# Starting the first expert row loads before the last unit's scatters, with an extra partial row count and moved PE warm-up work

A Trainium2 kernel in raw Bass, reviewed for correctness before it was run.

## The reference

~~~python
import numpy as np
import jax
import jax.numpy as jnp
def _softmax(x, axis=-1):
    return jax.nn.softmax(x, axis=axis)
def _gelu(x):
    return jax.nn.gelu(x, approximate=True)
def _silu(x):
    return jax.nn.silu(x)
def _sigmoid(x):
    return jax.nn.sigmoid(x)
def _layernorm(x, axis=-1, eps=1e-05):
    m = jnp.mean(x, axis=axis, keepdims=True)
    v = jnp.var(x, axis=axis, keepdims=True)
    return (x - m) / jnp.sqrt(v + eps)
def _scatter_add(tgt, idx, src, axis=0):
    return tgt.at[idx].add(src)
def _segment_sum(src, seg, n):
    return jax.ops.segment_sum(src, seg, n)
kernel_name = 'mk_metaformer_d1_conv_nhwc512_r4_fe1062'
def setup_inputs(seed: int=0):
    np.random.seed(seed)
    _w = jnp.asarray
    def _rec_inputs():
        import jax
        import jax.numpy as jnp
        _gk = jax.random.key(seed)
        x = -0.000125 + 0.9999 * jax.random.normal(jax.random.fold_in(_gk, 1), (16, 16, 16, 128), jnp.float32)
        return x
    x = _rec_inputs()
    def _L0_conv_setup():
        import jax, jax.numpy as jnp
        import numpy as np
        B, H, W, C = (16, 16, 16, 128)
        DIM, VDIM = (64, 64)
        key = jax.random.key(seed)
        ks = jax.random.split(key, 5)
        s = 0.02
        return {'x': jax.random.normal(ks[0], (B, H, W, C), jnp.float32), 'Wq': jax.random.normal(ks[1], (C, DIM), jnp.float32) * s, 'bq': jnp.zeros((DIM,), jnp.float32), 'Wk': jax.random.normal(ks[2], (C, VDIM), jnp.float32) * s, 'bk': jnp.zeros((VDIM,), jnp.float32), 'Wv': jax.random.normal(ks[3], (C, VDIM), jnp.float32) * s, 'bv': jnp.zeros((VDIM,), jnp.float32), 'Wr': jax.random.normal(ks[4], (DIM, C), jnp.float32) * s, 'br': jnp.zeros((C,), jnp.float32)}
    _L0_conv_all = _L0_conv_setup()
    _L0_conv_in = {k: v for k, v in _L0_conv_all.items() if k in ('Wq', 'bq', 'Wk', 'bk', 'Wv', 'bv', 'Wr', 'br')}
    del _L0_conv_all
    def _L0_ffn_setup():
        import jax, jax.numpy as jnp
        import numpy as np
        NUM_EXPERTS = 8
        TOP_K = 2
        key = jax.random.key(seed)
        ks = jax.random.split(key, 6)
        B, S, D, F, E = (2, 512, 128, 384, NUM_EXPERTS)
        scale = 0.02
        return {'x': jax.random.normal(ks[0], (B, S, D), dtype=jnp.float32), 'Wg': jax.random.normal(ks[1], (D, E), dtype=jnp.float32) * scale, 'W1': jax.random.normal(ks[2], (E, D, F), dtype=jnp.float32) * scale, 'W2': jax.random.normal(ks[3], (E, F, D), dtype=jnp.float32) * scale, 'W3': jax.random.normal(ks[4], (E, D, F), dtype=jnp.float32) * scale, 'b3': jax.random.normal(ks[5], (E, F), dtype=jnp.float32) * scale}
    _L0_ffn_all = _L0_ffn_setup()
    _L0_ffn_in = {k: v for k, v in _L0_ffn_all.items() if k in ('Wg', 'W1', 'W2', 'W3', 'b3')}
    del _L0_ffn_all
    return {'x': x, 'L0_conv_Wq': _L0_conv_in['Wq'], 'L0_conv_bq': _L0_conv_in['bq'], 'L0_conv_Wk': _L0_conv_in['Wk'], 'L0_conv_bk': _L0_conv_in['bk'], 'L0_conv_Wv': _L0_conv_in['Wv'], 'L0_conv_bv': _L0_conv_in['bv'], 'L0_conv_Wr': _L0_conv_in['Wr'], 'L0_conv_br': _L0_conv_in['br'], 'L0_ffn_Wg': _L0_ffn_in['Wg'], 'L0_ffn_W1': _L0_ffn_in['W1'], 'L0_ffn_W2': _L0_ffn_in['W2'], 'L0_ffn_W3': _L0_ffn_in['W3'], 'L0_ffn_b3': _L0_ffn_in['b3']}
def reference(x, L0_conv_Wq, L0_conv_bq, L0_conv_Wk, L0_conv_bk, L0_conv_Wv, L0_conv_bv, L0_conv_Wr, L0_conv_br, L0_ffn_Wg, L0_ffn_W1, L0_ffn_W2, L0_ffn_W3, L0_ffn_b3):
    import jax
    import jax.numpy as jnp
    def _L0_conv_ref(x, Wq, bq, Wk, bk, Wv, bv, Wr, br):
        import jax, jax.numpy as jnp
        import numpy as np
        B, H, W, C = (16, 16, 16, 128)
        DIM, VDIM = (64, 64)
        b, h, w, c = x.shape
        n = h * w
        q = (x @ Wq + bq).reshape(b, n, -1)
        k = (x @ Wk + bk).reshape(b, n, -1)
        v = (x @ Wv + bv).reshape(b, n, -1)
        attention_maps = jax.nn.softmax(k, axis=1)
        attention_vectors = jax.nn.softmax(v, axis=1)
        global_descriptors = jnp.einsum('bnd,bnv->bvd', q, attention_maps)
        out = jnp.einsum('bvd,bnv->bnd', global_descriptors, attention_vectors)
        out = out.reshape(b, h, w, -1)
        return out @ Wr + br
    def _L0_ffn_ref(x, Wg, W1, W2, W3, b3):
        import jax, jax.numpy as jnp
        import numpy as np
        NUM_EXPERTS = 8
        TOP_K = 2
        logits = jnp.einsum('bsd,de->bse', x, Wg)
        top_logits, top_idx = jax.lax.top_k(logits, TOP_K)
        top_w = jax.nn.softmax(top_logits, axis=-1)
        onehot = jax.nn.one_hot(top_idx, NUM_EXPERTS, dtype=x.dtype)
        C = jnp.sum(onehot * top_w[..., None], axis=-2)
        h = jnp.einsum('bsd,edf->bsef', x, W1)
        g = jnp.einsum('bsd,edf->bsef', x, W3) + b3
        act = jax.nn.silu(h) * g
        out = jnp.einsum('bse,bsef,efd->bsd', C, act, W2)
        return out
    def _gn(v, G=32, eps=1e-05):
        B_, H_, W_, C_ = v.shape
        g = v.reshape(B_, H_, W_, G, C_ // G)
        m = jnp.mean(g, axis=(1, 2, 4), keepdims=True)
        s = jnp.var(g, axis=(1, 2, 4), keepdims=True)
        return ((g - m) / jnp.sqrt(s + eps)).reshape(v.shape)
    def _ln_c(v, eps=1e-06):
        m = jnp.mean(v, axis=-1, keepdims=True)
        s = jnp.var(v, axis=-1, keepdims=True)
        return (v - m) / jnp.sqrt(s + eps)
    def _ln_t(v, eps=1e-05):
        m = jnp.mean(v, axis=-1, keepdims=True)
        s = jnp.var(v, axis=-1, keepdims=True)
        return (v - m) / jnp.sqrt(s + eps)
    def _to_tokens(v):
        B_, H_, W_, C_ = v.shape
        return v.reshape(B_, H_ * W_, C_)
    def _from_tokens(t, like):
        return t.reshape(like.shape)
    x = x + _L0_conv_ref(_ln_c(x), L0_conv_Wq, L0_conv_bq, L0_conv_Wk, L0_conv_bk, L0_conv_Wv, L0_conv_bv, L0_conv_Wr, L0_conv_br)
    t = _to_tokens(x)
    t = t + _L0_ffn_ref(_ln_t(t), L0_ffn_Wg, L0_ffn_W1, L0_ffn_W2, L0_ffn_W3, L0_ffn_b3)
    x = _from_tokens(t, x)
    return x
_drawn_inputs = setup_inputs
def setup_inputs(seed=0):
    import zlib
    import numpy as np
    out = dict(_drawn_inputs(seed))
    spreads = {'L0_conv_bq': (0.0, 0.8),
     'L0_conv_bk': (0.0, 0.8),
     'L0_conv_bv': (0.0, 0.8),
     'L0_conv_br': (0.0, 0.1)}
    factors = {'L0_conv_Wq': 8.0,
     'L0_conv_Wk': 8.0,
     'L0_conv_Wv': 8.0,
     'L0_conv_Wr': 8.0,
     'L0_ffn_Wg': 8.0,
     'L0_ffn_W1': 7.884,
     'L0_ffn_W2': 7.832,
     'L0_ffn_W3': 7.863,
     'L0_ffn_b3': 8.0}
    for name, (base, spread) in spreads.items():
        noise = np.random.default_rng([zlib.crc32(name.encode()), seed]).standard_normal(out[name].shape)
        drawn = base * np.exp(spread * noise) if base else spread * noise
        out[name] = jnp.asarray(drawn.astype(out[name].dtype))
    for name, factor in factors.items():
        out[name] = (out[name] * factor).astype(out[name].dtype)
    return out
~~~

## The kernel before

This version passed the check below.

Parts that the change does not touch are left out, as marked.

~~~python
from contextlib import ExitStack
import concourse.bass as bass
from concourse import mybir
F32 = mybir.dt.float32
F32R = mybir.dt.float32r
BF16 = mybir.dt.bfloat16
I32 = mybir.dt.int32
U32 = mybir.dt.uint32
ALU = mybir.AluOpType
ACT = mybir.ActivationFunctionType
AX = mybir.AxisListType
P = 128
LN_C_EPS = 1e-6
LN_T_EPS = 1e-5
def ds(start, size):
    return slice(start, start + size) if isinstance(start, int) else bass.ds(start, size)
class Step:
    def __init__(self, pair, offset):
        self.pair, self.offset = pair, offset
        self.par = offset % 2
        self.half = pair + offset // 2
        self.n = pair * 2 + offset
    def shift(self, k):
        return Step(self.pair, self.offset + k)
class Slot:
# ... lines 26 to 33 left out
    def has(self, k):
        return not isinstance(self.n, int) or 0 <= self.n + k < self.tiles
def build(nc, x, Wq, bq, Wk, bk, Wv, bv, Wr, br, Wg, W1, W2, W3, b3, out):
    B, H, W, C = x.shape
    TOK = B * H * W
    NT = TOK // P
    DIM = Wq.shape[1]
    VDIM = Wk.shape[1]
    E, _, F = W1.shape
    TPU = 4
    NU = NT // TPU
    IMG = H * W
    K = 2
    KF = F // P
    REGION = TOK + P
    NS = (K * TOK + E * (P - 1)) // P
    SPARE = NS - K * TOK // P
    LOADED_FIRST = 3
    EARLY = 3
    ROW = P + 2
    RING = 16
    RESULTS = 8
    LAST_RING = 4
    DEST, WEIGHT = P, P + 1
    assert IMG == 2 * P and C == P and 2 * DIM == P and 2 * VDIM == P and NU % 2 == 0
    assert E == NU and LOADED_FIRST == EARLY < E
    x_tok = x.rearrange("b h w c -> (b h w) c").rearrange("(b p s) c -> p b (s c)", p=P, s=2)
    out_tok = out.rearrange("b h w c -> (b h w) c").rearrange("(b p s) c -> p b (s c)", p=P, s=2)
    sorted_rows = nc.dram_tensor("sorted_rows", [E * REGION + SPARE * P, ROW], F32)
    result_rows = nc.dram_tensor("result_rows", [K * TOK + (E + SPARE) * P, P], F32)
    with ExitStack() as ctx:
        def sb(name, shape, dt=F32):
            return ctx.enter_context(nc.sbuf_tensor(name, shape, dt))
        def sem(name):
            return ctx.enter_context(nc.semaphore(name))
        bank = [ctx.enter_context(nc.psum_tensor(f"bank{i}", [P, 512], F32)) for i in range(8)]
        ident = sb("ident", [P, P])
        earlier = sb("earlier", [P, P], BF16)
        all_ones = sb("all_ones", [P, P], BF16)
        iota_e = sb("iota_e", [P, E])
        iota_ei = sb("iota_ei", [P, E], I32)
        region_i = sb("region_i", [P, E], I32)
        region = sb("region", [P, E])
        dest_ids = sb("dest_ids", [P, NT, K], I32)
        iota_s = sb("iota_s", [1, NS])
        iota_si = sb("iota_si", [1, NS], I32)
        eps = sb("eps", [P, 2, TPU])
        pad_rows = sb("pad_rows", [P, E + SPARE, ROW])
        wkv = sb("wkv", [P, P])
        bkv = sb("bkv", [P, 1])
# ... lines 84 to 129 left out
        member_sum = sb("member_sum", [P, E], BF16)
        seen = sb("seen", [P, E], BF16)
        gap = sb("gap", [P, TPU])
        gap_exp = sb("gap_exp", [P, TPU])
        gap_den = sb("gap_den", [P, TPU])
        warm = sb("warm", [1, 1])
        place = sb("place", [P, TPU, E])
        place_of = sb("place_of", [P, K * TPU, E])
        position = [sb(f"position{i}", [P, K * TPU], I32) for i in range(2)]
        count_i = sb("count_i", [1, E], I32)
        count_up = sb("count_up", [1, E], I32)
        tiles_i = sb("tiles_i", [1, E], I32)
        tiles_f = sb("tiles_f", [1, E])
        ends = [sb(f"ends{i}", [1, E]) for i in range(4)]
        past = sb("past", [1, NS, E])
        past_tiles = sb("past_tiles", [1, NS, E])
        slot_e = sb("slot_e", [1, NS])
        slot_first = sb("slot_first", [1, NS])
        slot_in = sb("slot_in", [1, NS])
        slot_base = sb("slot_base", [1, NS])
        slot_row = sb("slot_row", [1, NS], I32)
        slot_expert = sb("slot_expert", [1, NS], I32)
        ring_up = sb("ring_up", [1, RING])
        ring_upi = sb("ring_upi", [1, RING], I32)
        before_last = sb("before_last", [1, RING], I32)
        ring_tiles = sb("ring_tiles", [1, RING], I32)
        first_half = sb("first_half", [1, RING], I32)
        xs = [sb(f"xs{i}", [P, ROW]) for i in range(RING)]
        xs_hi = [sb(f"xs_hi{i}", [P, P], F32R) for i in range(2)]
        xs_lo = [sb(f"xs_lo{i}", [P, P], F32R) for i in range(2)]
        act_rows = [sb(f"act_rows{i}", [P, F]) for i in range(2)]
        act_hi = [sb(f"act_hi{i}", [P, F], F32R) for i in range(2)]
        act_lo = [sb(f"act_lo{i}", [P, F], F32R) for i in range(2)]
        w_flat = w_all[:].rearrange("p e j f -> p (e j f)")
        UC = TPU * C
        both = w_flat[:, 0:NU * K * UC]
        ys = [w_flat[:, NU * K * UC + i * P:NU * K * UC + (i + 1) * P] for i in range(RESULTS)]
        assert NU * K * UC + RESULTS * P <= E * 3 * F
        second = [both[:, (u * K + 1) * UC:(u * K + 1) * UC + F] for u in range(4)]
        silu_h, gate = second[0:2], second[2:4]
        y_parts = [sb(f"y_parts{i}", [P, 2, C]) for i in range(2)]
# ... lines 171 to 233 left out
        waited_pe = sem("waited_pe")
        counts_ps = sem("counts_ps")
        count_ready = sem("count_ready")
        table_ready = sem("table_ready")
        half_table = sem("half_table")
        waited_sp = sem("waited_sp")
        pads_in = sem("pads_in")
        xs_in = [sem(f"xs_in{i}") for i in range(RING)]
        xst_ps = sem("xst_ps")
# ... lines 243 to 246 left out
        silu_ready = sem("silu_ready")
        gate_ready = sem("gate_ready")
        act_ready = sem("act_ready")
        actt_ps = sem("actt_ps")
        act_hi_ready = sem("act_hi_ready")
        act_lo_ready = sem("act_lo_ready")
        y_ps = sem("y_ps")
        y_sb = sem("y_sb")
        y_sum = sem("y_sum")
        y_out = [sem(f"y_out{i}") for i in range(RING)]
        y_in = [[sem(f"y_in{i}_{k}") for k in range(K)] for i in range(LAST_RING)]
        half_ready = sem("half_ready")
        res_ready = sem("res_ready")
        out_done = sem("out_done")
        POOL_CONSTS = 8
        RANK = TPU * E
        EXPERT_LOADS = 16 * (2 + KF)
        SCATTERS = K * TPU
        block = ctx.enter_context(nc.Block())
        def at_least(eng, semaphore, value):
            if not (isinstance(value, int) and value <= 0):
                eng.wait_ge(semaphore, value)
        def wait_in_front(eng, own, *waits):
            for semaphore, value in waits:
                eng.wait_ge(semaphore, value)
            eng.sem_inc(own, 1)
        def exists(u):
            return 0 <= u.n < NU
        def has_norms(m):
            return 0 <= m.n < NU + 3
        def mean_var_read(n):
            return [] if isinstance(n, int) and n <= 0 else [(shift_ready, n)]
        def wait_norms(eng, m):
            if exists(m.shift(-1)):
                eng.wait_ge(xn_ready, m.n)
            else:
                at_least(eng, tn_ready, m.n - 3)
        def run_units(iteration):
            for i in range(-3, NU + 2):
                iteration(Step(0, i))
        def run_slots(eng, head, tail, before, load=None):
            before(Slot(0, 0, RING, NS))
            rounds = (NS - 1) // RING
            def turn(rnd, base):
                if load is not None:
                    load(Slot(rnd, base, RING, NS))
                for o in range(RING):
                    if o > 0 or not (isinstance(rnd, int) and base == 0):
                        tail(Slot(rnd, base + o - 1, RING, NS))
                    head(Slot(rnd, base + o, RING, NS))
# ... lines 297 to 305 left out
        def pad_region(eng, e):
            n_rows = eng.value_load(count_i[0:1, e:e + 1], min_val=0, max_val=TOK)
            eng.dma_start(sorted_rows[ds(n_rows + e * REGION, P), :], pad_rows[:, e, :]).then_inc(pads_in, 16)
        def load_experts(s, experts, engine):
            back = 0 if isinstance(s.n, int) and s.n == 0 else 4
# ... lines 311 to 317 left out
        def _(sp):
            def load_x(u):
                at_least(sp, x_in[u.par], u.half * 16)
                sp.dma_start(x_all[:, ds(u.n * TPU, TPU), :].rearrange("p (b s) c -> p b (s c)", s=2),
                             x_tok[:, ds(u.n * 2, 2), :]).then_inc(x_in[u.par], 16)
            load_x(Step(0, 0))
            for dst, src in ((wkv[:, 0:VDIM], Wk), (wkv[:, VDIM:P], Wv),
                             (bkv[0:VDIM, :], bk.unsqueeze(1)), (bkv[VDIM:P, :], bv.unsqueeze(1))):
                sp.dma_start(dst, src).then_inc(kv_in, 16)
            for u in range(1, 4):
                load_x(Step(0, u))
            def load_experts_of(first, last, done):
                sp.dma_start(w_all[:, first:last, 0, :], W1[first:last].rearrange("e c f -> c e f")).then_inc(done, 16)
                sp.dma_start(w_all[:, first:last, 1, :], W3[first:last].rearrange("e c f -> c e f")).then_inc(done, 16)
                for k in range(KF):
                    sp.dma_start(w_all[:, first:last, 2, k * C:(k + 1) * C],
                                 W2[first:last, k * P:(k + 1) * P, :].rearrange("e p d -> p e d")).then_inc(done, 16)
            load_experts_of(0, LOADED_FIRST, early_in)
            for u in range(4, NU):
                load_x(Step(0, u))
            load_experts_of(LOADED_FIRST, E, late_in)
            sp.dma_start(b3_all[:].rearrange("p e f -> p (e f)"),
                         b3.rearrange("e f -> (e f)").partition_broadcast(P)).then_inc(b3_in, 16)
            sp.wait_ge(pool_consts, POOL_CONSTS)
            for i in range(SPARE):
                first = E * REGION + i * P
                sp.dma_start(sorted_rows[first:first + P, :], pad_rows[:, E + i, :]).then_inc(pads_in, 16)
            def free_rows(u):
                sp.wait_ge(scattered[u.par], u.half * (16 * SCATTERS) + 16 * SCATTERS)
                sp.sem_inc(rows_free, 1)
            sp.sem_inc(rows_free, 2)
            with sp.Fori(0, NU // 2 - 1) as q:
                free_rows(Step(q, 0))
                free_rows(Step(q, 1))
            sp.wait_ge(count_ready, 1)
            for e in range(0, E, 2):
                pad_region(sp, e)
            sp.wait_ge(table_ready, 1)
            def load_rows(q, b):
                s = q * RING + b
                at_least(sp, y_out[b], q * 16)
                first = sp.value_load(slot_row[0:1, ds(s, 1)], min_val=0, max_val=E * REGION + (SPARE - 1) * P)
                if isinstance(s, int) and s == 0:
                    sp.wait_ge(pads_in, 16 * (E + SPARE))
                    for i in range(2):
                        sp.wait_ge(scattered[i], 16 * SCATTERS * (NU // 2))
                sp.dma_start(xs[b][:], sorted_rows[ds(first, P), :]).then_inc(xs_in[b], 16)
            for b in range(RING):
                load_rows(0, b)
            with sp.Fori(1, NS // RING) as q:
                for b in range(RING):
                    load_rows(q, b)
            for b in range(NS % RING):
                load_rows(NS // RING, b)
            def load_results(u, k):
                at_least(sp, y_in[u.ring][k], u.round * 16)
                src = result_rows[ds(u.n * TPU * P + k * TOK, TPU * P), :]
                sp.dma_start(both[:, ds((u.n * K + k) * UC, UC)].rearrange("p (b m) -> p b m", b=2),
                             src.rearrange("(b p s) c -> p b (s c)", p=P, s=2)).then_inc(y_in[u.ring][k], 16)
            def load_half(k):
                for o in range(LAST_RING):
                    load_results(Slot(0, o, LAST_RING, NU), k)
                with sp.Fori(1, NU // LAST_RING) as q:
                    for o in range(LAST_RING):
                        load_results(Slot(q, o, LAST_RING, NU), k)
            sp.wait_ge(half_table, 1)
            for b in range(RING):
                count = sp.value_load(first_half[0:1, b:b + 1], min_val=16, max_val=16 * ((NS + RING - 1) // RING))
                wait_in_front(sp, waited_sp, (y_out[b], count))
            load_half(0)
            for b in range(RING):
                sp.wait_ge(y_out[b], 16 * ((NS - b + RING - 1) // RING))
            load_half(1)
        @block.tensor
        def _(pe):
            def transpose_wq():
                pe.wait_ge(proj_in, 16 * 3)
                nc.tensor.transpose(bank[4][0:DIM, 0:P], wq[:], ident[:]).then_inc(wq_t_ps, 1)
            def weights_product():
                pe.wait_ge(wq_t_sb, 1)
                nc.tensor.matmul(bank[5][:, 0:C], wq_t[:], wr[:], start=True, stop=True).then_inc(wqr_ps, 1)
                pe.wait_ge(bq_wide_ready, 1)
                nc.tensor.matmul(bank[5][:, C:2 * C], bq_wide[:], wr[:], start=True, stop=True).then_inc(wqr_ps, 1)
            def transpose_xn(u):
                pe.wait_ge(xn_ready, u.n + 1)
# ... lines 403 to 406 left out
            def project_kv(u):
                pe.wait_ge(xnt_sb, u.n + 1)
                at_least(pe, exp_done, u.n)
                nc.tensor.matmul(bank[1][:], wkv[:], xn_t[:], start=True, stop=True).then_inc(kv_ps, 1)
            def transpose_probs(u):
                wait_in_front(pe, waited_pe, (probs_ready, u.n + 1), *([(pk_sb, u.n)] if exists(u.shift(-1)) else []))
# ... lines 413 to 417 left out
            def weigh_tokens(u):
                pe.wait_ge(pk_sb, u.n + 1)
                at_least(pe, mix_sb, u.n)
                for m in range(2):
                    for s in range(2):
                        last = nc.tensor.matmul(bank[3][:, m * VDIM:(m + 1) * VDIM], xn[u.par][:, 2 * m + s, :],
                                                pk[:, 2 * m + s, :], start=(s == 0), stop=(s == 1))
                last.then_inc(xk_ps, 1)
            def mix_channels(u):
                pe.wait_ge(xk_sb, u.n + 1)
                at_least(pe, wqr_sb, 2)
                for m in range(2):
                    last = nc.tensor.matmul(bank[3][VDIM:P, P + m * C:P + (m + 1) * C],
                                            xk[:, m * VDIM:(m + 1) * VDIM], wqr[:], start=True, stop=True)
                last.then_inc(mix_ps, 1)
            def spread_br(u):
                at_least(pe, x1_ready, u.n)
                pe.wait_ge(br_ready, 1)
                nc.tensor.matmul(bank[4][:].rearrange("p (t c) -> p t c", t=TPU), ones_row[:],
                                 br_parts[:].unsqueeze(1).broadcast_to([2, TPU, C]), start=True, stop=False)
            def attend(u):
                pe.wait_ge(mix_sb, u.n + 1)
                for t in range(TPU):
                    m, s = t // 2, t % 2
                    o = bank[4][:, t * C:(t + 1) * C]
                    last = nc.tensor.matmul(o, probs[u.par][VDIM:P, m, s * P:(s + 1) * P],
                                            mix[VDIM:P, m * C:(m + 1) * C], start=False, stop=(t == TPU - 1))
                last.then_inc(attn_ps, 1)
            def transpose_tn(u):
                pe.wait_ge(tn_ready, u.n + 1)
                at_least(pe, tnt_sb, u.n)
                for t in range(TPU):
                    last = nc.tensor.transpose(bank[5][:, t * P:(t + 1) * P], row_buf[u.par][:, t, 0, 0:C], ident[:])
                last.then_inc(tnt_ps, 1)
            def route(u):
                pe.wait_ge(tnt_sb, u.n + 1)
                at_least(pe, rows_ready, u.n)
                for t in range(TPU):
                    last = nc.tensor.matmul(bank[6][:, t * E:(t + 1) * E], tn_t[:, t * P:(t + 1) * P], wg[:],
                                            start=True, stop=True)
                last.then_inc(logits_ps, 1)
            def rank(u):
                pe.wait_ge(member_ready, u.n + 1)
                o = bank[6][:, RANK:RANK + TPU * E]
                nc.tensor.matmul(o, earlier[:], member[:].rearrange("p t e -> p (t e)"),
                                 start=True, stop=False)
                nc.tensor.matmul(o.rearrange("p (t e) -> p t e", e=E), all_ones[:],
                                 seen[:].unsqueeze(1).broadcast_to([P, TPU, E]), start=False, stop=False)
                for t in range(TPU - 1):
                    rest = TPU - 1 - t
                    last = nc.tensor.matmul(o[:, (t + 1) * E:TPU * E].rearrange("p (t e) -> p t e", e=E), all_ones[:],
                                            member[:, t:t + 1, :].broadcast_to([P, rest, E]),
                                            start=False, stop=(rest == 1))
                last.then_inc(rank_ps, 1)
            def keep_busy(n):
                for _ in range(n):
                    nc.tensor.matmul(bank[7][:].rearrange("p (a b) -> p a b", a=4), all_ones[:],
                                     all_ones[:].unsqueeze(1).broadcast_to([P, 4, P]), start=True, stop=True)
            def iteration(i):
                later, new, old, rated = i.shift(2), i.shift(1), i.shift(-1), i.shift(-2)
                if exists(i):
                    transpose_probs(i)
                    spread_br(i)
                if exists(rated):
                    rank(rated)
                if exists(i):
                    weigh_tokens(i)
                    mix_channels(i)
                if exists(new):
                    project_kv(new)
                if exists(i):
                    attend(i)
                if exists(old):
                    transpose_tn(old)
                if i.n == -2:
                    transpose_wq()
                if exists(later):
                    transpose_xn(later)
                if i.n == -2:
                    weights_product()
                if exists(old):
                    route(old)
                if i.n in (-1, 0):
                    keep_busy(8)
            pe.wait_ge(dve_consts, 2)
            keep_busy(10)
            pe.wait_ge(pool_consts, POOL_CONSTS)
            pe.wait_ge(kv_in, 16 * 4)
            run_units(iteration)
            pe.wait_ge(rows_ready, NU)
            nc.tensor.matmul(bank[7][:, 0:E], all_ones[:], seen[:], start=True, stop=True).then_inc(counts_ps, 1)
            pe.wait_ge(table_ready, 1)
            pe.wait_ge(scattered[0], 16 * SCATTERS * (NU // 2))
            keep_busy(44)
            pe.wait_ge(early_lo_ready, EARLY)
            pe.wait_ge(w_lo_ready, E - EARLY)
            def transpose_rows(s):
                at_least(pe, xs_lo_ready, s.n)
                pe.wait_ge(xs_in[s.ring], 16 * s.round + 16)
                nc.tensor.transpose(bank[0][:, 0:P], xs[s.ring][:, 0:P], ident[:]).then_inc(xst_ps, 1)
            def up(s, e):
                if not s.has(1):
                    pe.wait_ge(xs_lo_ready, s.n + 1)
                for j in range(2):
                    w = [w_up[:, ds(e, 1), j, half, :].rearrange("p a f -> p (a f)") for half in range(2)]
                    o = bank[1 + 2 * j + s.par][:, 0:F]
                    nc.tensor.matmul(o, xs_hi[s.par][:], w[0], start=True, stop=False)
                    nc.tensor.matmul(o, xs_lo[s.par][:], w[0], start=False, stop=False)
                    nc.tensor.matmul(o, xs_hi[s.par][:], w[1], start=False, stop=True).then_inc((h_ps, g_ps)[j], 1)
            def transpose_act(s):
                pe.wait_ge(act_ready, s.n + 1)
                for k in range(KF):
                    last = nc.tensor.transpose(bank[5 + s.par][:, k * P:(k + 1) * P],
                                               act_rows[s.par][:, k * P:(k + 1) * P], ident[:])
                last.then_inc(actt_ps, 1)
            def down(s, e):
# ... lines 534 to 536 left out
                for k in range(KF):
                    nc.tensor.matmul(bank[7][:, 0:2 * C], act_hi[s.par][:, k * P:(k + 1) * P], w[k],
                                     start=(k == 0), stop=False)
                pe.wait_ge(act_lo_ready, s.n + 1)
                for k in range(KF):
                    last = nc.tensor.matmul(bank[7][:, 0:C], act_lo[s.par][:, k * P:(k + 1) * P], w[k][:, 0:C],
                                            start=False, stop=(k == KF - 1))
                last.then_inc(y_ps, 1)
# ... lines 545 to 558 left out
        def _(act):
# ... lines 560 to 672 left out
            for e in range(1, E, 2):
                pad_region(act, e)
            act.wait_ge(rows_ready, NU)
            nc.scalar.activation(warm[:], gap_exp[0:1, 0:1], ACT.Silu)
            def copy_rows_t(s):
# ... lines 678 to 711 left out
            with act.Fori(0, NU // 2) as q:
                store(Step(q, 0))
                store(Step(q, 1))
            act.wait_ge(out_done, 16 * NU)
        @block.vector
        def _(dve):
# ... lines 718 to 720 left out
            nc.vector.memset(seen[:], 0.0)
            nc.vector.memset(all_ones[:], 1.0).then_inc(dve_consts, 1)
            dve.wait_ge(pool_consts, POOL_CONSTS)
            nc.vector.tensor_copy(iota_e[:], iota_ei[:])
            nc.vector.tensor_copy(region[:], region_i[:])
            nc.vector.tensor_copy(ring_up[:], ring_upi[:])
            nc.vector.tensor_copy(iota_s[:], iota_si[:]).then_inc(dve_consts, 1)
            def after(ins, semaphore, value):
                ins.then_inc(semaphore, 1)
# ... lines 730 to 750 left out
            def add_eps(m):
# ... lines 752 to 754 left out
                at_least(dve, bn_t_steps, (m.n - 2) * 2)
                nc.vector.tensor_tensor(var_eps[:], mean_var[:, :, :, 1], eps[:], ALU.add).then_inc(var_ready, 1)
            def find_shift(m):
                dve.wait_ge(rough_ready, m.n + 1)
# ... lines 759 to 765 left out
                nc.vector.scalar_tensor_tensor(out=shift[:], in0=mean_var[:, :, :, 0], scalar=-1.0, in1=rstd[:],
                                               op0=ALU.mult, op1=ALU.mult).then_inc(shift_ready, 1)
            def split_br():
                dve.wait_ge(br_hi_ready, 1)
# ... lines 770 to 772 left out
                nc.vector.scalar_tensor_tensor(out=br_parts[:], in0=br_lo[:].bitcast(F32), scalar=ident[0:2, 1:2],
                                               in1=br_first[:], op0=ALU.mult, op1=ALU.add).then_inc(br_ready, 1)
            def add_mix_bias(u):
                dve.wait_ge(mix_ps, u.n + 1)
                at_least(dve, attn_ps, u.n)
                nc.vector.tensor_tensor(mix[VDIM:P, :].rearrange("p (m c) -> p m c", m=2),
                                        bank[3][VDIM:P, P:P + 2 * C].rearrange("p (m c) -> p m c", m=2),
                                        bqr[VDIM:P, :].unsqueeze(1).broadcast_to([VDIM, 2, C]),
                                        ALU.add).then_inc(mix_sb, 1)
            def max_kv(u):
                dve.wait_ge(kv_ps, u.n + 1)
                after(nc.vector.tensor_reduce(neg_max[:], bank[1][:].rearrange("p (m n) -> p m n", m=2), AX.X,
                                              ALU.max, negate=True), max_steps, u.n + 1)
                nc.vector.tensor_scalar(exp_bias[:], neg_max[:], bkv[:, 0:1], bkv[:, 0:1],
                                        ALU.subtract, ALU.add).then_inc(kv_bias, 1)
            def invert_sums(u):
                dve.wait_ge(exp_done, u.n + 1)
                at_least(dve, probs_ready, u.n)
                nc.vector.reciprocal(inv_sum[:], exp_sum[:]).then_inc(inv_ready, 1)
            def add_x(u):
                dve.wait_ge(attn_ps, u.n + 1)
                nc.vector.tensor_tensor(x1_all[:, ds(u.n * TPU, TPU), :],
                                        bank[4][:].rearrange("p (t c) -> p t c", t=TPU),
                                        x1_all[:, ds(u.n * TPU, TPU), :], ALU.add).then_inc(x1_ready, 1)
            def choose_pair(u):
                wait_in_front(dve, waited_dve, (logits_ps, u.n + 1))
# ... lines 799 to 802 left out
            def choose_experts(u):
# ... lines 804 to 807 left out
                after(nc.vector.tensor_tensor(
                    chosen[:], iota_e[:].unsqueeze(1).unsqueeze(1).broadcast_to([P, K, TPU, E]),
                    top_idx[:, :, 0:K].rearrange("p t k -> p k t").unsqueeze(3).broadcast_to([P, K, TPU, E]),
                    ALU.is_equal), pick_steps, u.n * 3 + 3)
                nc.vector.tensor_tensor(member[:], chosen[:, 0], chosen[:, 1], ALU.add).then_inc(member_ready, 1)
            def split_weights(u):
                done = (u.n - EARLY) * 2
                dve.wait_ge(w_hi_ready, done + 1)
                nc.vector.tensor_tensor(w_up[:, ds(u.n, 1), :, 1, :].rearrange("p a j f -> p (a j) f"),
                                        w_all[:, ds(u.n, 1), 0:2, :].rearrange("p a j f -> p (a j) f"),
                                        w_up[:].bitcast(F32)[:, ds(u.n, 1), :, 0, :].rearrange("p a j f -> p (a j) f"),
                                        ALU.subtract)
                dve.wait_ge(w_hi_ready, done + 2)
                nc.vector.tensor_tensor(w_down[:, ds(u.n, 1), :, 1, :].rearrange("p a k c -> p (a k) c"),
                                        w_all[:, ds(u.n, 1), 2, :].rearrange("p a (k c) -> p (a k) c", k=KF),
                                        w_down[:].bitcast(F32)[:, ds(u.n, 1), :, 0, :].rearrange("p a k c -> p (a k) c"),
                                        ALU.subtract).then_inc(w_lo_ready, 1)
            def weigh_and_place(u):
# ... lines 826 to 840 left out
                after(nc.vector.tensor_tensor(place_of[:].rearrange("p (k t) e -> p k t e", k=K), chosen[:],
                                              place[:].unsqueeze(1).broadcast_to([P, K, TPU, E]), ALU.mult),
                      place_steps, u.n * 3 + 2)
                with nc.allow_low_precision("whole numbers below 2^24, and sums of up to four ones"):
                    nc.vector.tensor_reduce(position[u.par][:], place_of[:], AX.X, ALU.add)
                    after(nc.vector.tensor_reduce(member_sum[:], member[:].rearrange("p t e -> p e t"), AX.X, ALU.add),
                          place_steps, u.n * 3 + 3)
                nc.vector.tensor_tensor(seen[:], seen[:], member_sum[:], ALU.add).then_inc(rows_ready, 1)
            def iteration(i):
                later, new, old, rated = i.shift(2), i.shift(1), i.shift(-1), i.shift(-2)
                if exists(rated):
                    weigh_and_place(rated)
                if has_norms(later):
                    find_shift(later)
                if i.n == -2:
                    dve.wait_ge(proj_in, 16 * 3)
                    nc.vector.tensor_copy(bq_wide[:], bq_col[:].broadcast_to([DIM, P])).then_inc(bq_wide_ready, 1)
                    dve.wait_ge(kv_in, 16 * 4)
                if exists(i.shift(3)):
# ... lines 860 to 866 left out
                if exists(i):
                    add_x(i)
                if exists(new):
                    invert_sums(new)
                if exists(i):
                    stats_of_x1(i)
                if has_norms(i.shift(3)):
                    add_eps(i.shift(3))
                if exists(old):
                    choose_pair(old)
                    choose_experts(old)
                if 0 < i.n <= E - EARLY:
                    split_weights(i.shift(EARLY - 1))
            run_units(iteration)
            chain = [0]
            def link(ins):
                chain[0] += 1
                after(ins, table_steps, chain[0])
            dve.wait_ge(counts_ps, 1)
            nc.vector.tensor_copy(count_i[:], bank[7][0:1, 0:E]).then_inc(count_ready, 1)
            link(nc.vector.tensor_scalar(count_up[:], bank[7][0:1, 0:E], float(P - 1), None, ALU.add))
            link(nc.vector.tensor_single_scalar(tiles_i[:], count_up[:], P.bit_length() - 1, ALU.arith_shift_right))
            link(nc.vector.tensor_copy(tiles_f[:], tiles_i[:]))
            run = tiles_f
            for i in range(E.bit_length() - 1):
                d = 1 << i
                nc.vector.tensor_copy(ends[i][:, 0:d], run[:, 0:d])
                link(nc.vector.tensor_tensor(ends[i][:, d:E], run[:, d:E], run[:, 0:E - d], ALU.add))
                run = ends[i]
            link(nc.vector.tensor_tensor(past[:], run[:].unsqueeze(1).broadcast_to([1, NS, E]),
                                         iota_s[:].unsqueeze(2).broadcast_to([1, NS, E]), ALU.is_le))
            nc.vector.tensor_reduce(slot_e[:], past[:], AX.X, ALU.add)
            link(nc.vector.tensor_tensor(past_tiles[:], past[:], tiles_f[:].unsqueeze(1).broadcast_to([1, NS, E]),
                                         ALU.mult))
            nc.vector.tensor_scalar(slot_expert[:], slot_e[:], float(E - 1), None, ALU.min)
            link(nc.vector.tensor_reduce(slot_first[:], past_tiles[:], AX.X, ALU.add))
            link(nc.vector.tensor_tensor(slot_in[:], iota_s[:], slot_first[:], ALU.subtract))
            link(nc.vector.tensor_scalar(slot_base[:], slot_e[:], float(REGION), None, ALU.mult))
            nc.vector.scalar_tensor_tensor(out=slot_row[:], in0=slot_in[:], scalar=float(P), in1=slot_base[:],
                                           op0=ALU.mult, op1=ALU.add).then_inc(table_ready, 1)
            link(nc.vector.tensor_tensor(before_last[:], ring_up[:], run[:, E - 2:E - 1].broadcast_to([1, RING]), ALU.add))
            link(nc.vector.tensor_single_scalar(ring_tiles[:], before_last[:], RING.bit_length() - 1,
                                                ALU.arith_shift_right))
            nc.vector.tensor_scalar(first_half[:], ring_tiles[:], 1.0, 16.0, ALU.max, ALU.mult).then_inc(half_table, 1)
            dve.wait_ge(table_ready, 1)
            dve.wait_ge(b3_in, 16)
            def add_b3(s, e):
                dve.wait_ge(g_ps, s.n + 1)
                nc.vector.tensor_tensor(gate[s.par][:], bank[3 + s.par][:, 0:F],
                                        b3_all[:, ds(e, 1), :].rearrange("p a f -> p (a f)"),
                                        ALU.add).then_inc(gate_ready, 1)
            def gated(s):
                dve.wait_ge(gate_ready, s.n + 1)
                dve.wait_ge(silu_ready, s.n + 1)
                at_least(dve, actt_ps, s.n - 1)
                nc.vector.tensor_tensor(act_rows[s.par][:], silu_h[s.par][:], gate[s.par][:],
                                        ALU.mult).then_inc(act_ready, 1)
            def split_rows(s):
                dve.wait_ge(xs_hi_ready, s.n + 1)
# ... lines 926 to 943 left out
            run_slots(dve, head, tail, split_rows,
                      lambda s: load_experts(s, dve_experts, mybir.EngineType.DVE))
            def add_half(u, k, done):
                x1 = x1_all[:, ds(u.n * TPU, TPU), :].rearrange("p t c -> p (t c)")
                y = both[:, ds((u.n * K + k) * UC, UC)]
                dve.wait_ge(y_in[u.ring][k], u.round * 16 + 16)
                if k == 1:
                    dve.wait_ge(half_ready, NU)
                nc.vector.tensor_tensor(y if k == 1 else x1, x1, y, ALU.add).then_inc(done, 1)
            for k, done in ((0, half_ready), (1, res_ready)):
                with dve.Fori(0, NU // LAST_RING) as q:
# ... lines 955 to 957 left out
        def _(pool):
# ... lines 959 to 974 left out
            def scatter_rows(u):
                wait_in_front(pool, waited_pool, (tn_ready, u.n + 1), (rows_ready, u.n + 1))
                for k in range(K):
                    for t in range(TPU):
                        c = k * TPU + t
                        nc.gpsimd.indirect_dma_start(
                            out=sorted_rows.ap(),
                            out_offset=bass.IndirectOffsetOnAxis(ap=position[u.par][:, c:c + 1], axis=0),
                            in_=row_buf[u.par][:, t, k, :], in_offset=None).then_inc(scattered[u.par], 16)
            def iteration(i):
                if exists(i.shift(-2)):
# ... lines 986 to 1004 left out
            def sum_result(s):
# ... lines 1006 to 1009 left out
                nc.gpsimd.tensor_tensor(ys[s.ring % RESULTS][:], y_parts[s.par][:, 0, :], y_parts[s.par][:, 1, :],
                                        ALU.add).then_inc(y_sum, 1)
            def scatter_result(s):
                wait_in_front(pool, waited_pool, (y_sum, s.n + 1))
# ... lines 1014 to 1030 left out
INPUTS = ("x", "L0_conv_Wq", "L0_conv_bq", "L0_conv_Wk", "L0_conv_bk", "L0_conv_Wv", "L0_conv_bv", "L0_conv_Wr",
          "L0_conv_br", "L0_ffn_Wg", "L0_ffn_W1", "L0_ffn_W2", "L0_ffn_W3", "L0_ffn_b3")
def kernel(**inputs):
# ... lines 1034 to 1038 left out
    for name in INPUTS:
        a = np.ascontiguousarray(inputs[name])
        arrays[f"{name}_dram"] = a
        args.append(nc.dram_tensor(f"{name}_dram", a.shape, mybir.dt.from_np(a.dtype), kind="ExternalInput").ap())
    out = nc.dram_tensor("out_dram", inputs["x"].shape, F32, kind="ExternalOutput").ap()
# ... lines 1044 to 1047 left out
~~~

## The change

The first slots belong to expert 0, and a tile that was already full before the last unit needs neither that unit's scatters nor any expert's padding rows. PE therefore counts `seen` a second time, just before the last `rank`. DVE turns expert 0's partial count into per-slot thresholds, `rows_needed` and `pads_needed`, which SP loads into registers for the first `FILLED_FIRST` slots, so full tiles load early and the rest wait for everything. PE's warm-up matmuls move to `bank[0]`, so they can run while DVE builds the slot table from `bank[7]`.

~~~diff
--- before.py
+++ after.py
@@ -53,8 +53,9 @@
     ROW = P + 2
     RING = 16
     RESULTS = 8
     LAST_RING = 4
+    FILLED_FIRST = 8
     DEST, WEIGHT = P, P + 1
     assert IMG == 2 * P and C == P and 2 * DIM == P and 2 * VDIM == P and NU % 2 == 0
     assert E == NU and LOADED_FIRST == EARLY < E
     x_tok = x.rearrange("b h w c -> (b h w) c").rearrange("(b p s) c -> p b (s c)", p=P, s=2)
@@ -148,8 +149,14 @@
         slot_in = sb("slot_in", [1, NS])
         slot_base = sb("slot_base", [1, NS])
         slot_row = sb("slot_row", [1, NS], I32)
         slot_expert = sb("slot_expert", [1, NS], I32)
+        filled_up = sb("filled_up", [1, RING], I32)
+        filled_i = sb("filled_i", [1, RING], I32)
+        filled_f = sb("filled_f", [1, RING])
+        is_filled = sb("is_filled", [1, RING])
+        rows_needed = sb("rows_needed", [1, RING], I32)
+        pads_needed = sb("pads_needed", [1, RING], I32)
         ring_up = sb("ring_up", [1, RING])
         ring_upi = sb("ring_upi", [1, RING], I32)
         before_last = sb("before_last", [1, RING], I32)
         ring_tiles = sb("ring_tiles", [1, RING], I32)
@@ -261,8 +268,10 @@
         POOL_CONSTS = 8
         RANK = TPU * E
         EXPERT_LOADS = 16 * (2 + KF)
         SCATTERS = K * TPU
+        ROWS_FILLED = 16 * SCATTERS * (NU // 2 - 1)
+        ROWS_ALL = 16 * SCATTERS * (NU // 2)
         block = ctx.enter_context(nc.Block())
         def at_least(eng, semaphore, value):
             if not (isinstance(value, int) and value <= 0):
                 eng.wait_ge(semaphore, value)
@@ -357,11 +366,16 @@
                 s = q * RING + b
                 at_least(sp, y_out[b], q * 16)
                 first = sp.value_load(slot_row[0:1, ds(s, 1)], min_val=0, max_val=E * REGION + (SPARE - 1) * P)
                 if isinstance(s, int) and s == 0:
+                    sp.wait_ge(scattered[0], 16 * SCATTERS * (NU // 2))
+                if isinstance(s, int) and s < FILLED_FIRST:
+                    rows = sp.value_load(rows_needed[0:1, s:s + 1], min_val=ROWS_FILLED, max_val=ROWS_ALL)
+                    pads = sp.value_load(pads_needed[0:1, s:s + 1], min_val=16 * SPARE, max_val=16 * (E + SPARE))
+                    wait_in_front(sp, waited_sp, (scattered[1], rows), (pads_in, pads))
+                elif isinstance(s, int) and s == FILLED_FIRST:
+                    sp.wait_ge(scattered[1], ROWS_ALL)
                     sp.wait_ge(pads_in, 16 * (E + SPARE))
-                    for i in range(2):
-                        sp.wait_ge(scattered[i], 16 * SCATTERS * (NU // 2))
                 sp.dma_start(xs[b][:], sorted_rows[ds(first, P), :]).then_inc(xs_in[b], 16)
             for b in range(RING):
                 load_rows(0, b)
             with sp.Fori(1, NS // RING) as q:
@@ -455,8 +469,10 @@
                 for t in range(TPU):
                     last = nc.tensor.matmul(bank[6][:, t * E:(t + 1) * E], tn_t[:, t * P:(t + 1) * P], wg[:],
                                             start=True, stop=True)
                 last.then_inc(logits_ps, 1)
+            def count_rows(o, done):
+                nc.tensor.matmul(o, all_ones[:], seen[:], start=True, stop=True).then_inc(done, 1)
             def rank(u):
                 pe.wait_ge(member_ready, u.n + 1)
                 o = bank[6][:, RANK:RANK + TPU * E]
                 nc.tensor.matmul(o, earlier[:], member[:].rearrange("p t e -> p (t e)"),
@@ -468,18 +484,21 @@
                     last = nc.tensor.matmul(o[:, (t + 1) * E:TPU * E].rearrange("p (t e) -> p t e", e=E), all_ones[:],
                                             member[:, t:t + 1, :].broadcast_to([P, rest, E]),
                                             start=False, stop=(rest == 1))
                 last.then_inc(rank_ps, 1)
-            def keep_busy(n):
+            def keep_busy(n, o=bank[7]):
                 for _ in range(n):
-                    nc.tensor.matmul(bank[7][:].rearrange("p (a b) -> p a b", a=4), all_ones[:],
+                    nc.tensor.matmul(o[:].rearrange("p (a b) -> p a b", a=4), all_ones[:],
                                      all_ones[:].unsqueeze(1).broadcast_to([P, 4, P]), start=True, stop=True)
             def iteration(i):
                 later, new, old, rated = i.shift(2), i.shift(1), i.shift(-1), i.shift(-2)
                 if exists(i):
                     transpose_probs(i)
                     spread_br(i)
                 if exists(rated):
+                    if rated.n == NU - 1:
+                        pe.wait_ge(rows_ready, NU - 1)
+                        count_rows(bank[7][:, E:2 * E], counts_ps)
                     rank(rated)
                 if exists(i):
                     weigh_tokens(i)
                     mix_channels(i)
@@ -504,12 +523,11 @@
             pe.wait_ge(pool_consts, POOL_CONSTS)
             pe.wait_ge(kv_in, 16 * 4)
             run_units(iteration)
             pe.wait_ge(rows_ready, NU)
-            nc.tensor.matmul(bank[7][:, 0:E], all_ones[:], seen[:], start=True, stop=True).then_inc(counts_ps, 1)
+            count_rows(bank[7][:, 0:E], counts_ps)
+            keep_busy(24, bank[0])
             pe.wait_ge(table_ready, 1)
-            pe.wait_ge(scattered[0], 16 * SCATTERS * (NU // 2))
-            keep_busy(44)
             pe.wait_ge(early_lo_ready, EARLY)
             pe.wait_ge(w_lo_ready, E - EARLY)
             def transpose_rows(s):
                 at_least(pe, xs_lo_ready, s.n)
@@ -881,11 +899,14 @@
             chain = [0]
             def link(ins):
                 chain[0] += 1
                 after(ins, table_steps, chain[0])
-            dve.wait_ge(counts_ps, 1)
+            dve.wait_ge(counts_ps, 2)
             nc.vector.tensor_copy(count_i[:], bank[7][0:1, 0:E]).then_inc(count_ready, 1)
+            nc.vector.tensor_copy(filled_up[:], bank[7][0:1, E:E + 1].broadcast_to([1, RING]))
             link(nc.vector.tensor_scalar(count_up[:], bank[7][0:1, 0:E], float(P - 1), None, ALU.add))
+            link(nc.vector.tensor_single_scalar(filled_i[:], filled_up[:], P.bit_length() - 1, ALU.arith_shift_right))
+            nc.vector.tensor_copy(filled_f[:], filled_i[:])
             link(nc.vector.tensor_single_scalar(tiles_i[:], count_up[:], P.bit_length() - 1, ALU.arith_shift_right))
             link(nc.vector.tensor_copy(tiles_f[:], tiles_i[:]))
             run = tiles_f
             for i in range(E.bit_length() - 1):
@@ -900,9 +921,13 @@
                                          ALU.mult))
             nc.vector.tensor_scalar(slot_expert[:], slot_e[:], float(E - 1), None, ALU.min)
             link(nc.vector.tensor_reduce(slot_first[:], past_tiles[:], AX.X, ALU.add))
             link(nc.vector.tensor_tensor(slot_in[:], iota_s[:], slot_first[:], ALU.subtract))
+            nc.vector.tensor_tensor(is_filled[:], iota_s[:, 0:RING], filled_f[:], ALU.is_lt)
             link(nc.vector.tensor_scalar(slot_base[:], slot_e[:], float(REGION), None, ALU.mult))
+            link(nc.vector.tensor_scalar(rows_needed[:], is_filled[:], -float(ROWS_ALL - ROWS_FILLED), float(ROWS_ALL),
+                                         ALU.mult, ALU.add))
+            link(nc.vector.tensor_scalar(pads_needed[:], is_filled[:], -16.0 * E, 16.0 * (E + SPARE), ALU.mult, ALU.add))
             nc.vector.scalar_tensor_tensor(out=slot_row[:], in0=slot_in[:], scalar=float(P), in1=slot_base[:],
                                            op0=ALU.mult, op1=ALU.add).then_inc(table_ready, 1)
             link(nc.vector.tensor_tensor(before_last[:], ring_up[:], run[:, E - 2:E - 1].broadcast_to([1, RING]), ALU.add))
             link(nc.vector.tensor_single_scalar(ring_tiles[:], before_last[:], RING.bit_length() - 1,
~~~

## The check

The check is the build for the chip, then a run in the instruction-level simulator with its race detector on. The run must end, and the outputs must be finite and agree with the reference within bounds. The ways it can end:

A. it passes
B. a data race: two accesses to the same memory (SBUF, PSUM or DRAM) that nothing orders, a PSUM bank conflict among them
C. a semaphore race: a wait that different increments can meet, or an increment or clear that is not ordered with a wait and can change what the wait sees
D. deadlock or hang: instructions wait on each other for ever, whether the build finds the cycle, the simulator stops, or the run times out
E. NaN or inf turns up in an output or on the way
F. wrong values: finite, but they differ from the reference by more than the check allows
G. a read of memory that was never written or still holds another tile's data, or an access out of bounds
H. the build refuses the kernel: no space, an operand or instruction that the hardware rules do not allow, or a check of the builder such as low-precision accumulation
I. the chip stops the program with an error

## The review, before the run

Numbers: TOK = 4096, NU = E = 8, NS = 71, SPARE = 7, SCATTERS = 8. This gives ROWS_FILLED = 384, ROWS_ALL = 512 and pad thresholds of 112 or 240.

**Partial count.** `count_rows(bank[7][:, E:2 * E], counts_ps)` runs at i = 9, after `pe.wait_ge(rows_ready, NU - 1)`, so `seen` holds units 0 to 6. DVE's update of `seen` for unit 7 needs the rank results. `rank(rated)` follows the count in PE order, so the overwrite is ordered. `seen` is at most 32 per partition, exact in bf16. Safe.

**Bank 7.** The second count has `start=True` in the same bank. Per the Trainium skill's PSUM page, that clears written-bits and not data, so column E survives. DVE waits for `counts_ps` 2. PE reuses bank 7 only after `table_ready`, when DVE's reads are done. Safe.

**Bank 0.** `keep_busy(24, bank[0])` follows `rows_ready` 8, and `project_kv(7)` already waited for `xnt_sb` 8. `transpose_rows` overwrites it later on the same engine. Safe as far as the shown code goes. Dropping PE's wait on `scattered[0]` removes no PSUM ordering, since PE has already waited for `tn_ready` 8 and `rows_ready` 8, and Pool's last scatters on `scattered[0]` (unit 6) waited only for 7 of each.

**DVE chain.** `filled_up`, `filled_f` and `is_filled` are each followed by a linked instruction before they are read. This is the idiom already used for `slot_e`. `rows_needed` and `pads_needed` are linked before the instruction that raises `table_ready`, which SP awaits. The values are 384 or 512 and 112 or 240, inside the `value_load` limits.

**Tile contents.** For s < filled, slot s is expert 0's tile s and ends at or below its count after seven units. Only units 0 to 6 wrote it, and pads start at the final count. The earlier version already wrote pads beside indirect scatters to other rows, so exact-address overlap looks acceptable. From s = 8 on, everything has been awaited.

**scattered.** `scattered[0]` is awaited at its total, 512. `scattered[1]` at 384 means units 1, 3 and 5. SP already passed that value in `free_rows(Step(q, 1))` at q = 2. The `rows_free` count should hold unit 7's row buffer, hence its scatters, until then. Unambiguous.

**pads_in: least trust.** It receives 15 DMA completions of 16. Seven come from SP's spare tiles, four from SP's even experts and four from ACT's odd experts. The old wait took the total, 240, which only all fifteen can meet. For filled slots, `(pads_in, pads)` now waits for 112.

Nothing earlier waits for the spares to complete. Both engines issue the expert pads after `count_ready`, while the spares may still be in flight. ACT's four are not ordered with SP's wait at all. Six spares and one ACT pad reach 112 just as well as seven spares do. The Trainium skill's page "DMA: Bandwidth & Descriptors" says an intermediate count does not tell which bytes landed.

Elsewhere the kernel avoids this. `load_x` waits for the previous load on its semaphore, `y_in` is split by ring and half, and the other shared DMA counters shown are awaited at totals or at ordered steps.

The branch is live: expert 0 gets roughly 3584·2/8 = 896 rows in seven units, about seven full tiles. No filled tile needs a pad row, so values stay right. A detector that checks semaphores would still see one wait that several sets of increments can satisfy.

**Other.** The six new [1, 16] tensors cost a few hundred bytes per partition. No new cyclic wait appears. No new unwritten read was found.

Chances: A 36%, B 6%, C 48%, D 2%, E 0.5%, F 2%, G 1%, H 4%, I 0.5%.

Forecast: C

## The result

The version failed with a semaphore race.

~~~text
SemaphoreRace: SP (I-199) waits for semaphore $171 pads_in >= 112, which can be met by SP (I-82) (incremented it to 16), SP (I-83) (incremented it to 32), SP (I-84) (incremented it to 48), SP (I-85) (incremented it to 64), SP (I-86) (incremented it to 80), SP (I-87) (incremented it to 96), SP (I-88) (incremented it to 112) and also by Activation (I-4736) (incremented it to 144), SP (I-135) (incremented it to 160), Activation (I-4752) (incremented it to 176), SP (I-151) (incremented it to 192), Activation (I-4768) (incremented it to 208), SP (I-167) (incremented it to 224), Activation (I-4784) (incremented it to 240): on hardware the wait may pass after either.
~~~

## The repair

A later version passed the same check. Against the failing version:

~~~diff
--- before.py
+++ after.py
@@ -149,19 +149,18 @@
         slot_in = sb("slot_in", [1, NS])
         slot_base = sb("slot_base", [1, NS])
         slot_row = sb("slot_row", [1, NS], I32)
         slot_expert = sb("slot_expert", [1, NS], I32)
         filled_up = sb("filled_up", [1, RING], I32)
         filled_i = sb("filled_i", [1, RING], I32)
         filled_f = sb("filled_f", [1, RING])
         is_filled = sb("is_filled", [1, RING])
         rows_needed = sb("rows_needed", [1, RING], I32)
-        pads_needed = sb("pads_needed", [1, RING], I32)
         ring_up = sb("ring_up", [1, RING])
         ring_upi = sb("ring_upi", [1, RING], I32)
         before_last = sb("before_last", [1, RING], I32)
         ring_tiles = sb("ring_tiles", [1, RING], I32)
         first_half = sb("first_half", [1, RING], I32)
         xs = [sb(f"xs{i}", [P, ROW]) for i in range(RING)]
         xs_hi = [sb(f"xs_hi{i}", [P, P], F32R) for i in range(2)]
         xs_lo = [sb(f"xs_lo{i}", [P, P], F32R) for i in range(2)]
         act_rows = [sb(f"act_rows{i}", [P, F]) for i in range(2)]
@@ -361,26 +360,25 @@
             sp.wait_ge(count_ready, 1)
             for e in range(0, E, 2):
                 pad_region(sp, e)
             sp.wait_ge(table_ready, 1)
             def load_rows(q, b):
                 s = q * RING + b
                 at_least(sp, y_out[b], q * 16)
                 first = sp.value_load(slot_row[0:1, ds(s, 1)], min_val=0, max_val=E * REGION + (SPARE - 1) * P)
                 if isinstance(s, int) and s == 0:
+                    sp.wait_ge(pads_in, 16 * (E + SPARE))
                     sp.wait_ge(scattered[0], 16 * SCATTERS * (NU // 2))
                 if isinstance(s, int) and s < FILLED_FIRST:
                     rows = sp.value_load(rows_needed[0:1, s:s + 1], min_val=ROWS_FILLED, max_val=ROWS_ALL)
-                    pads = sp.value_load(pads_needed[0:1, s:s + 1], min_val=16 * SPARE, max_val=16 * (E + SPARE))
-                    wait_in_front(sp, waited_sp, (scattered[1], rows), (pads_in, pads))
+                    wait_in_front(sp, waited_sp, (scattered[1], rows))
                 elif isinstance(s, int) and s == FILLED_FIRST:
                     sp.wait_ge(scattered[1], ROWS_ALL)
-                    sp.wait_ge(pads_in, 16 * (E + SPARE))
                 sp.dma_start(xs[b][:], sorted_rows[ds(first, P), :]).then_inc(xs_in[b], 16)
             for b in range(RING):
                 load_rows(0, b)
             with sp.Fori(1, NS // RING) as q:
                 for b in range(RING):
                     load_rows(q, b)
             for b in range(NS % RING):
                 load_rows(NS // RING, b)
             def load_results(u, k):
@@ -920,19 +918,18 @@
             link(nc.vector.tensor_tensor(past_tiles[:], past[:], tiles_f[:].unsqueeze(1).broadcast_to([1, NS, E]),
                                          ALU.mult))
             nc.vector.tensor_scalar(slot_expert[:], slot_e[:], float(E - 1), None, ALU.min)
             link(nc.vector.tensor_reduce(slot_first[:], past_tiles[:], AX.X, ALU.add))
             link(nc.vector.tensor_tensor(slot_in[:], iota_s[:], slot_first[:], ALU.subtract))
             nc.vector.tensor_tensor(is_filled[:], iota_s[:, 0:RING], filled_f[:], ALU.is_lt)
             link(nc.vector.tensor_scalar(slot_base[:], slot_e[:], float(REGION), None, ALU.mult))
             link(nc.vector.tensor_scalar(rows_needed[:], is_filled[:], -float(ROWS_ALL - ROWS_FILLED), float(ROWS_ALL),
                                          ALU.mult, ALU.add))
-            link(nc.vector.tensor_scalar(pads_needed[:], is_filled[:], -16.0 * E, 16.0 * (E + SPARE), ALU.mult, ALU.add))
             nc.vector.scalar_tensor_tensor(out=slot_row[:], in0=slot_in[:], scalar=float(P), in1=slot_base[:],
                                            op0=ALU.mult, op1=ALU.add).then_inc(table_ready, 1)
             link(nc.vector.tensor_tensor(before_last[:], ring_up[:], run[:, E - 2:E - 1].broadcast_to([1, RING]), ALU.add))
             link(nc.vector.tensor_single_scalar(ring_tiles[:], before_last[:], RING.bit_length() - 1,
                                                 ALU.arith_shift_right))
             nc.vector.tensor_scalar(first_half[:], ring_tiles[:], 1.0, 16.0, ALU.max, ALU.mult).then_inc(half_table, 1)
             dve.wait_ge(table_ready, 1)
             dve.wait_ge(b3_in, 16)
             def add_b3(s, e):
~~~

## Which parts matter

Each of these was run through the same check:

- only the part of the repair at lines 370 to 370 (from `sp.wait_ge(scattered[0], 16 * SCATTERS * (NU // 2))`) of the failing version: passed the check
- only the part of the repair at lines 373 to 377 (from `pads = sp.value_load(pads_needed[0:1, s:s + 1], min_val=16 * SPARE, ma`) of the failing version: failed with a data race ("RaceCondition: Single-core race (core 0) / READ(sorted_rows) without proper synchronization with prior op WRITE(sorted_rows) that updates pads_in to 128, but this READ only waited on pads_in >= 0. Both are SDMA packets (numbered per (queue, engine) ring, over the whole run, in the order their producers registered them): prior is packets on HWDGE queue of SP (qSPDynamicHW) engines 0,1,2,3,4,5,6,7,8,9,10,11,12,13,14,15 (#30 on engine 0); current is packets on HWDGE queue of SP (qSPDynamicHW) engines 0,1,2,3,4,5,6,7,8,9,10,11,12,13,14,15 (#44 on engine 0): ")
- only the part of the repair at lines 929 to 929 (from `link(nc.vector.tensor_scalar(pads_needed[:], is_filled[:], -16.0 * E, `) of the failing version: read memory that it had not written, or went out of bounds ("RuntimeError: Attempt to read data for sbuf tensor pads_needed (id: 100) accessed memory that's uninitialized")

## Why

**The fault.** One semaphore, `pads_in`, counts fifteen DMAs, and the new wait takes a part of that count. SP adds 16 for each of the SPARE = 7 writes of `pad_rows[:, E + i, :]`. `pad_region` adds 16 for each of the E = 8 experts, the even ones from SP and the odd ones from ACT. The total is 16 · 15 = 240.

The earlier version waited only for `16 * (E + SPARE)` = 240. Only all fifteen completions together can reach that.

The change computes `pads_needed` as is_filled · (−16 · 8) + 240. That is 112 for a filled slot and 240 otherwise. SP then runs `wait_in_front(sp, waited_sp, (scattered[1], rows), (pads_in, pads))`. The message's `pads_in >= 112` shows that `is_filled` was 1 for at least one slot in this run.

112 is 16 · 7, the number that the seven spares give. Nothing makes the spares come first. After issuing them SP waits on `scattered`, `count_ready` and `table_ready`, but not on `pads_in` before the new wait. The expert pads can therefore be in flight with the spares on the same counter, four of them issued by ACT.

The message lists both groups. I-82 to I-88 on SP took the count from 0 to 112. ACT's four (144, 176, 208, 240) and three more of SP's (160, 192, 224) could meet the wait as well. In the simulated order the spares did bring the count to 112; the checker objects because another order is allowed.

**What removes it.** The decisive line is `sp.wait_ge(pads_in, 16 * (E + SPARE))`, put back at s == 0. The run with that part alone passed, although it kept `pads_needed` and the wait on it. Once SP has seen 240, a later wait for 112 or 240 is already met, and no choice of increments is left. This cures the fault, because the total can only be met by all fifteen.

Removing SP's waits on `pads_in` does not cure it. The run with only lines 373 to 377 deleted SP's waits on `pads_in` altogether and failed with a data race: a read of `sorted_rows` against the SP write that takes `pads_in` to 128. Removing only the writing of `pads_needed` left SP loading it unwritten. With the early wait in place, deleting the tensor, its load and its DVE instruction is tidying.

**The cost.** Every slot now waits for all pads again. What stays is the early start on scatters: of `scattered[1]`, filled slots still need only 384 instead of 512. The second count, the `bank[0]` warm-up and `rows_needed` all remain in the version that passed, so none of them alone makes the check fail.

**Not settled.** The message does not list the increment to 128: each of its two groups already makes 112 with seven increments of 16. Which slot's wait is I-199 is not shown. A separate semaphore for the spares would give 112 a single meaning (not run). The checker would then likely accept a filled tile's read beside the expert pads: the data race run had dropped the wait for later slots too, and by the count below the read it caught is one of theirs. If each SP DMA puts one packet on engine 0, numbered from 0, then #30 is expert 0's pads, #31 to #33 are the other even experts' pads, and #44 is slot 10, past `FILLED_FIRST`.

## On a chip

On a chip the wait could pass on some other mix of completions, and the Trainium skill's page "DMA: Bandwidth & Descriptors" says that an intermediate count does not tell which bytes have landed. By the code a filled slot reads only rows below expert 0's count after seven units, while pads start at the final count and the spares lie past all regions, so no wrong value follows from this wait as it stands; it is a guarantee that does not hold. No run on a chip is shown.

## The review in hindsight

The review named the failing wait and chose the right letter. The deciding step was to list every contributor to `pads_in` (seven spares, four expert pads from SP, four from ACT) and compare the old threshold with the new: "The old wait took the total, 240, which only all fifteen can meet." It then looked for an earlier wait that would separate the groups and found none: "Nothing earlier waits for the spares to complete." The tool's list of SP and Activation increments is that mixture.

Its finding that the `scattered[1]` wait at 384 is unambiguous also held: the version that passed keeps that wait. So do the partial count and the move to `bank[0]`.

One statement went further than the review had grounds for. "exact-address overlap looks acceptable" was inferred from the earlier version's pads beside scatters. The run without pad waits did report a data race on `sorted_rows`, but by the packet count above on slot 10's read, past `FILLED_FIRST`; the filled slots' reads were issued before it without a report.

## What to carry to other kernels

When a wait on a shared DMA semaphore is lowered from the total to a part, list every DMA that increments it, on every engine, and find the wait that makes the intended ones come first. If there is none, the part has no meaning: wait for the total first, as the repair here does. Deleting the waits on that semaphore is not a substitute: here the run that dropped all of SP's waits on it, the one for the total included, left a read unordered with a write and gave a data race. A threshold loaded from a register needs the same count for each value it can take.
